# A change to a kernel

A Trainium2 kernel in raw Bass. Each change is traced through the code before it is run; then its result is given, and at the end why.

## The inputs

From the reference program:

~~~python
kernel_name = 'mk_decoder_postln_d1_seqx_r8_0ee990'
~~~

The reference program's inputs, by name, type and shape:

~~~text
x: float32 [8, 128, 128]
ctx_1024: float32 [8, 77, 128]
L0_attn_Wq: float32 [128, 128]
L0_attn_bq: float32 [128]
L0_attn_Wk: float32 [128, 128]
L0_attn_bk: float32 [128]
L0_attn_Wv: float32 [128, 128]
L0_attn_bv: float32 [128]
L0_attn_Wpos: float32 [128, 128]
L0_attn_Wout: float32 [128, 128]
L0_attn_bout: float32 [128]
L0_attn_u_bias: float32 [16, 8]
L0_attn_v_bias: float32 [16, 8]
L0_attn_ln_gamma: float32 [128]
L0_attn_ln_beta: float32 [128]
L0_ffn_Wr: float32 [128, 16]
L0_ffn_Wg: float32 [16, 128, 64]
L0_ffn_Wu: float32 [16, 128, 64]
L0_ffn_Wd: float32 [16, 64, 128]
L0_ffn_Sg: float32 [128, 128]
L0_ffn_Su: float32 [128, 128]
L0_ffn_Sd: float32 [128, 128]
~~~

## The kernel

This version passes the check below. Parts that the changes do not touch are left out, as marked.

~~~python
from contextlib import ExitStack
import concourse.bass as bass
from concourse import mybir
P = 128
ALU = mybir.AluOpType
ACT = mybir.ActivationFunctionType
AX = mybir.AxisListType.X
F32 = mybir.dt.float32
F32R = mybir.dt.float32r
F16 = mybir.dt.float16
BF16 = mybir.dt.bfloat16
U32 = mybir.dt.uint32
B, T, D = 8, 128, 128
S = 77
H, DH = 16, 8
E, F = 16, 64
HG = 4
NG = H // HG
PARTS = 4
POS = 2 * T
KPT = B * T + POS
CI = 16
NCH = T // CI
GL = 2
HF = NG // GL
UNITS = NCH * HF
SLOTS = 3
IH = 2
TI = T // IH
TM = B * T // P // IH
UH = UNITS // IH
UCOL = 2 * 512
BLK = 32
NBLK = UCOL // BLK
G = 2
GN = B // G
GT = GN * T
Q = 4
QN = B // Q
PAIRS = E // 2
HID = PAIRS + 1
EPS = 1e-5
VW = 2 * DH + 1
SC = DH ** -0.5
BIG = 1e30
SHARED = PAIRS
NK = G * HID
KEY_HI, KEY_LO, QUERY_HI, QUERY_LO = range(4)
JOBS = ([("table", 0, 0, 0), ("table", 0, 1, 0)]
# ... lines 50 to 54 left out
FIRST_JOBS, SECOND_JOBS = 10, 18
JOBS_DVE = [n for n in range(len(JOBS)) if n < FIRST_JOBS and n % 2 == 1]
JOBS_ACT = [n for n in range(len(JOBS)) if n not in JOBS_DVE]
CQ = TI // CI
PAIR_SLOTS = 3
def decoder_block(nc, x, ctx_n, ctx_t, w_proj, w_r, w_ffn, w_down, cols, rows, pos_emb, ident_d, sel_d, tie_d, out):
    es = ExitStack()
    with es:
        def sb(name, shape, dt):
            return es.enter_context(nc.sbuf_tensor(name, shape, dt))
        def sem(name):
            return es.enter_context(nc.semaphore(name))
        ps = es.enter_context(nc.psum_tensor("ps", [P, 8, 512], F32))
        x_sb = sb("x_sb", [P, B, D], F32)
        wp = sb("wp", [P, 5, D], F32)
        wr = sb("wr", [P, E], F32)
        cl = sb("cl", [P, 6], F32)
        rw = sb("rw", [P, 2, D], F32)
        pe_sb = sb("pe_sb", [P, POS], F32)
        i_warm = sb("i_warm", [P, 512], BF16)
        ident = sb("ident", [P, P], F32)
        st = sb("st", [P, B, 6], F32)
        mv = sb("mv", [P, B, 2], F32)
        ve = sb("ve", [P, B], F32)
        half = sb("half", [P, B], F32)
        rstd = sb("rstd", [P, B], F32)
        negm = sb("negm", [P, B], F32)
# ... lines 82 to 110 left out
        ph_f = ph[:, :, :, :, :].rearrange("p a h b t -> p (a h b t)").bitcast(F32)
        pl_f = pl[:, :, :, :, :].rearrange("p a h b t -> p (a h b t)").bitcast(F32)
        wf = ph_f[:, H * B * TI // 2:H * B * TI // 2 + 2 * HID * P].rearrange("p (n c) -> p n c", c=P)
        def per_tile(v):
            return v.rearrange("p (b c) -> p b c", b=B)
# ... lines 116 to 123 left out
        pr, key, s1, s2, cw, tie = (sb(n, [P, B, E], F32)[:, :, :] for n in ("pr", "key", "s1", "s2", "cw", "tie"))
        x2 = sb("x2", [P, B, D], F32)[:, :, :]
        moe_c = sb("moe_c", [P, 2 * UCOL], F32)
        p32 = moe_c[:, 0:2 * UCOL].rearrange("p (k n) -> p k n", k=2)
        wd = moe_c[:, 0:HID * D].rearrange("p (n c) -> p n c", n=HID)
        sel = moe_c[:, HID * D:HID * D + PAIRS * P // 2].bitcast(F16).rearrange("p (n c) -> p n c", n=PAIRS)
        cwT = sb("cwT", [P, B * T], F16)[:, :]
        th, ga, gu, cwr, hh = (ph_f[:, n * 3 * GT:(n + 1) * 3 * GT].rearrange("p (k t) -> p k t", k=3) for n in range(5))
        o_sb = per_tile(pl_f[:, 0:B * D])
        def unit(u):
            return ps[:, 2 * (u % SLOTS):2 * (u % SLOTS) + 2, :]
        def place_of(u):
            return CQ * (u // UH) + u % CQ, u // CQ % HF
        def batch_of(t, bl):
            return 2 * (t % TM) + bl
        def rows_of(bl):
            return slice(TI * bl, TI * (bl + 1))
        def pv_bank(t):
            return 6 + t % 2 if t < TM else (4, 5, 1, 3)[t - TM]
        def sems(*names):
            return [sem(n) for n in names]
        x_in = sems("x_in0", "x_in1")
        id_in, wp_in, pe_in, cl_in, rw_in, wf_in, wr_in = sems(
            "id_in", "wp_in", "pe_in", "cl_in", "rw_in", "wf_in", "wr_in")
        ctx_in, moe_in, out_done = sems("ctx_in", "moe_in", "out_done")
        cwT_zero, picks_set, copies_zero, copies_set, rep_ps, rep_act, rep_dve = sems(
            "cwT_zero", "picks_set", "copies_zero", "copies_set", "rep_ps", "rep_act", "rep_dve")
        q_in = [sem(f"q_in{n}") for n in range(PAIR_SLOTS)]
        dve_step, half_set, qd_zero, warm_set, consts_set = sems("dve_step", "half_set", "qd_zero", "warm_set", "consts_set")
        act_warm = sem("act_warm")
        negm_ready, off_ready = sems("negm_ready", "off_ready")
        var_ready, rstd_ready, xh_ready, xT_ps, xnT_ready, qb_ready = sems(
            "var_ready", "rstd_ready", "xh_ready", "xT_ps", "xnT_ready", "qb_ready")
# ... lines 157 to 165 left out
        z_ready, ctxu_ready = sems("z_ready", "ctxu_ready")
        x2_ready, x2T_ps, x2h_ready, x2T_ready, x2l_ready = sems(
            "x2_ready", "x2T_ps", "x2h_ready", "x2T_ready", "x2l_ready")
        lg_ps, lg_ready, pr_ready, cw_ready, cwT_ps, cwT_hi, cwT_ready = sems(
            "lg_ps", "lg_ready", "pr_ready", "cw_ready", "cwT_ps", "cwT_hi", "cwT_ready")
        gate_ps, up_ps, th_ready, ga_ready, gu_ready, cwr_ps, cwr_ready, hid_ready, y_tile, o_ready = sems(
            "gate_ps", "up_ps", "th_ready", "ga_ready", "gu_ready", "cwr_ps", "cwr_ready", "hid_ready", "y_tile",
            "o_ready")
        def steps(text):
            return [(w.rstrip("0123456789"), int(w[len(w.rstrip("0123456789")):])) for w in text.split()]
        PE_STEPS = steps("""
# ... lines 177 to 179 left out
            shift10 shift11 ctxT0 ctxT1 scores13 shift12 attn0 scores14 attn1 shift13 scores15 norm0 warm3 norm1
            cross0 cross1 shift14 warm2 probs0 warm5 shift15 mix0 probs1 warm6 mix1 warm5 pv4 pv5 next0 pv6 next1 pv7
            lg0 lg1 warm3 gate_up0 gate_up1 ctxT2 ctxT3 attn2 attn3 gate_up2 down0 cwT0 norm2 gate_up3 cross2 gate_up4
            norm3 cwr1 gate_up5 cross3 cwr2 probs2 down1 mix2 cwr3 gate_up6 down2 cwr4 probs3 down3 cwr5 mix3 next2
            gate_up7 cwr6 lg2 gate_up8 down4 next3 down5 lg3 cwr7 down6 cwr8 gate_up9 gate_up10 down7 cwT1 down8
            gate_up11 cwr10 down9 gate_up12 cwr11 down10 gate_up13 cwr12 down11 gate_up14 cwr13 gate_up15 cwr14 down12
            gate_up16 cwr15 gate_up17 cwr16 down13 down14 cwr17 down15 down16 down17""")
        ACT_STEPS = steps("""
            job10 job11 job12 job13 job14 job15 job16 job17 shift0 query1 shift1 shift2 job18 job19 shift3 job20 job21
            shift4 job22 job23 shift5 job24 job25 shift6 value0 shift7 value1 shift8 shift9 shift10 shift11 ctxT0
            ctxT1 shift12 shift13 attn0 attn1 norm0 norm1 cross0 shift14 probs0 cross1 shift15 probs1 mix0 mix1 next0
            next1 router0 gate_up0 gate_up1 ctxT2 ctxT3 gate_up2 attn2 cwT0 norm2 attn3 gate_up3 cross2 gate_up4 cwr1
            norm3 gate_up5 cwr2 probs2 cross3 cwr3 gate_up6 cwr4 probs3 mix2 cwr5 next2 gate_up7 cwr6 mix3 gate_up8
            next3 cwr7 router1 cwr8 gate_up9 gate_up10 cwT1 gate_up11 cwr10 gate_up12 cwr11 y0 gate_up13 cwr12 y1
            gate_up14 cwr13 gate_up15 cwr14 gate_up16 cwr15 gate_up17 cwr16 cwr17 y2 y3""")
        DVE_STEPS = steps("""
            scores0 scores1 scores2 query1 scores3 scores4 scores5 scores6 scores7 scores8 value0 scores9 value1
            scores10 pv0 pv1 scores11 pv2 pv3 scores12 scores13 attn0 attn1 scores14 cross0 scores15 cross1 mix0 mix1
            pv4 pv5 pv6 pv7 router0 pick0 hidden0 attn2 attn3 hidden1 hidden2 cwT0 cross2 hidden3 cross3 hidden4 mix2
            hidden5 hidden6 mix3 hidden7 hidden8 router1 pick1 hidden9 cwT1 hidden10 y0 hidden11 y1 hidden12 hidden13
            hidden14 hidden15 hidden16 hidden17 y2 y3""")
        POOL_STEPS = steps("""
            shift0 shift1 shift2 shift3 shift4 shift5 shift6 shift7 shift8 shift9 pv0 pv1 pv2 pv3 shift10 shift11
# ... lines 203 to 205 left out
        NORMS = [s for s in DVE_STEPS if s[0] in ("attn", "mix", "y")]
        def norm_no(stage, q):
            return Q + NORMS.index((stage, q))
        def mid(q):
            return 6 + q % 2
        def y_place(b):
            return (5, b * D) if b < GN else (6 + (b - GN) // QN, (b - GN) % QN * D)
        CW_BANK = 4
        WARM_BANK = 2
        def routed(k):
            return k % HID != 0
        def n_routed(k):
            return k - k // HID
        def job_bank(n):
            return (0, 1, 2, 5)[n % 4] if n < FIRST_JOBS else 6 + n % 2 if n < SECOND_JOBS else 7 - n % 2
        def wait_job(engine, n):
            mine, done = (JOBS_DVE, rep_dve) if n in JOBS_DVE else (JOBS_ACT, rep_act)
            engine.wait_ge(done, mine.index(n) + 1)
        def wait_jobs(engine, n):
            engine.wait_ge(rep_act, sum(m <= n for m in JOBS_ACT))
            engine.wait_ge(rep_dve, sum(m <= n for m in JOBS_DVE))
        def job_views(n):
            kind, part, g, s = JOBS[n]
            src = ps[:, job_bank(n), :]
            if kind == "table":
                return kp[:, 2 * g:2 * g + 2, B * T:KPT], src.rearrange("p (g t) -> p g t", g=2)
            if kind == "key":
                return kp[:, g, part * GT:(part + 1) * GT], src
            dst = q_dn[:, part, :, g, s, :]
            if s == 0:
                return dst.rearrange("p c (b i) -> p c b i", b=B), src.rearrange("p (b c i) -> p c b i", b=B, c=CQ)
            return dst.rearrange("p c (i b) -> p c i b", b=B), src.rearrange("p (b c i) -> p c i b", b=B, c=CQ)
        block = es.enter_context(nc.Block())
        @block.sync
        def _(sp):
            for g in range(G):
                sp.dma_start(x_sb[:, g * GN:(g + 1) * GN, :], x[:, g * GN:(g + 1) * GN, :]).then_inc(x_in[g], 16)
            sp.dma_start(rw[:, :, :], rows.partition_broadcast(P)).then_inc(rw_in, 16)
            sp.wait_ge(wp_in, 16)
            sp.dma_start(wf, w_ffn.rearrange("p (n c) -> p n c", c=P)).then_inc(wf_in, 16)
            sp.dma_start(wr[:, :], w_r).then_inc(wr_in, 16)
            def spread_q(pair):
                c, hf = place_of(2 * pair)
                ih, cq = divmod(c, CQ)
                slot = pair % PAIR_SLOTS
                if pair == 0:
                    sp.wait_ge(qd_zero, PAIR_SLOTS)
                if pair >= PAIR_SLOTS:
                    sp.wait_ge(scores, 2 * (pair - PAIR_SLOTS) + 2)
                last = max(n for n, job in enumerate(JOBS)
                           if job[0] == "query" and job[1] == ih and job[2] // GL == hf)
                wait_jobs(sp, last)
                for h in range(HG):
                    rows_h = slice(32 * h, 32 * h + 32)
                    sp.dma_start(qd[rows_h, slot, h].rearrange("p c g s t -> p c (g s t)"),
                                 q_dn[rows_h, ih, cq:cq + 2, GL * hf:GL * hf + GL].rearrange("p c g s t -> p c (g s t)")
                                 ).then_inc(q_in[slot], 16)
            for pair in range(UNITS // 2):
                spread_q(pair)
                if pair == UH // 2 + PAIR_SLOTS - 1:
                    sp.wait_ge(scores, UH)
                    sp.dma_start(ct, ctx_t.rearrange("p (b s) -> p b s", b=B)).then_inc(ctx_in, 16)
                    sp.dma_start(cn[0:S], ctx_n.rearrange("b s d -> s b d")).then_inc(ctx_in, 16)
            sp.dma_start(tie, tie_d.partition_broadcast(P)).then_inc(moe_in, 16)
            sp.wait_ge(p_lo, UNITS)
            sp.dma_start(sel[0:64], sel_d).then_inc(moe_in, 16)
            sp.dma_start(wd, w_down.rearrange("p (n c) -> p n c", c=D)).then_inc(moe_in, 16)
            for q in range(Q):
                sp.wait_ge(o_ready, q + 1)
                sp.dma_start(out[:, q * QN:(q + 1) * QN, :],
                             o_sb[:, q * QN:(q + 1) * QN, :]).then_inc(out_done, 16)
            sp.wait_ge(out_done, 16 * Q)
        @block.gpsimd
        def _(pool):
            nc.gpsimd.memset(half[:, :], -0.5).then_inc(half_set, 1)
            pool.wait_ge(half_set, 1)
            def power(n, q):
                pool.wait_ge(var_ready, n + 1)
                nc.gpsimd.tensor_tensor(rstd[:, q * QN:(q + 1) * QN], ve[:, q * QN:(q + 1) * QN],
                                        half[:, q * QN:(q + 1) * QN], ALU.pow).then_inc(rstd_ready, 1)
                pool.wait_ge(rstd_ready, n + 1)
                pool.wait_ge(negm_ready, n + 1)
                nc.gpsimd.tensor_tensor(off[:, q * QN:(q + 1) * QN], negm[:, q * QN:(q + 1) * QN],
                                        rstd[:, q * QN:(q + 1) * QN], ALU.mult).then_inc(off_ready, 1)
# ... lines 290 to 298 left out
            nc.gpsimd.memset(vp[:, :, :, VW - 1:VW], 1.0).then_inc(consts_set, 1)
            pool.wait_ge(consts_set, 3)
            pool.wait_ge(id_in, 16)
            for n in range(2):
                nc.gpsimd.tensor_copy(i2[n * 2 * BLK:(n + 1) * 2 * BLK, :], ident[0:2 * BLK, 0:2 * BLK]).then_inc(consts_set, 1)
                pool.wait_ge(consts_set, 4 + n)
            pool.wait_ge(wf_in, 16)
            nc.gpsimd.tensor_copy(wfh[:, :, :], wf).then_inc(wf_hi, 1)
            pool.wait_ge(wf_hi, 1)
            nc.gpsimd.tensor_tensor(wfl[:, :, :], wf, wfh[:, :, :].bitcast(F32), ALU.subtract).then_inc(wf_lo, 1)
            nc.gpsimd.memset(cwT[0:64], 0.0).then_inc(cwT_zero, 1)
            pool.wait_ge(xh_ready, Q)
            pool.wait_ge(bias_ready, 1)
            nc.gpsimd.tensor_tensor(x_sb[:, :, :], x_sb[:, :, :], rw[:, 1:2, :].broadcast_to([P, B, D]),
                                    ALU.add).then_inc(xb_ready, 1)
            def exp_rest(u):
                c, hf = place_of(u)
                pool.wait_ge(p_hi, u + 1)
                heads = slice(hf * GL * HG, (hf + 1) * GL * HG)
                ih, i0 = divmod(CI * c, TI)
                hi = ph[:, ih, heads, :, i0:i0 + CI].rearrange("p h b i -> p (h b) i")
                lo = pl[:, ih, heads, :, i0:i0 + CI].rearrange("p h b i -> p (h b) i")
                nc.gpsimd.tensor_tensor(lo, p32[:, u % 2, :].rearrange("p (n i) -> p n i", i=CI), hi,
                                        ALU.subtract).then_inc(p_lo, 1)
            def hidden(k):
                pool.wait_ge(gu_ready, k + 1)
                pool.wait_ge(cwr_ready, n_routed(k))
                if k >= 3:
                    pool.wait_ge(y_tile, GN * (k - 2))
                nc.gpsimd.tensor_tensor(hh[:, k % 3, :], gu[:, k % 3, :], cwr[:, k % 3, :], ALU.mult).then_inc(hid_ready, 1)
            for stage, n in POOL_STEPS:
                if stage == "shift":
                    exp_rest(n)
# ... lines 332 to 349 left out
        def _(act):
# ... lines 351 to 354 left out
            def split_hi(dst, src, bias=0.0):
                return nc.scalar.activation(dst, src, ACT.Identity, bias=bias)
# ... lines 357 to 369 left out
            def norm(n, q, dst, src, ready):
                act.wait_ge(off_ready, n + 1)
                for b in range(q * QN, (q + 1) * QN):
                    last = nc.scalar.activation(dst[:, b, :], src[:, b, :], ACT.Identity, bias=off[:, b:b + 1],
                                                scale=rstd[:, b:b + 1])
                last.then_inc(ready, 1)
# ... lines 376 to 387 left out
            def q_heads(ih):
                act.wait_ge(q_ps, ih + 1)
                for s in range(2):
                    split_hi(q_c[:, 0, ih, s, :], ps[:, 5 + ih, :], qb[:, s:s + 1]).then_inc(q_hi, 1)
            def copy_out(n):
                act.wait_ge(rep_ps, n + 1)
                dst, src = job_views(n)
                nc.scalar.copy(dst, src).then_inc(rep_act, 1)
# ... lines 396 to 404 left out
            def value_heads(g):
                act.wait_ge(v_ps, g + 1)
                split_hi(vp[:, g * GN:(g + 1) * GN, :, 0:DH].rearrange("p b h d -> p (b h) d"),
                         ps[:, (7, 6)[g], :].rearrange("p (n d) -> p n d", d=DH)).then_inc(v_hi, 1)
# ... lines 409 to 422 left out
            def evacuate(dst, q, ready, done, parts=P):
                act.wait_ge(ready, q + 1)
                nc.scalar.copy(dst[0:parts, q * QN:(q + 1) * QN, :],
                               ps[0:parts, mid(q), 0:QN * T].rearrange("p (b t) -> p b t", b=QN)).then_inc(done, 1)
            for stage, n in ACT_STEPS:
# ... lines 428 to 458 left out
                elif stage == "router":
                    act.wait_ge(lg_ready, n + 1)
                    nc.scalar.activation(pr[:, n * GN:(n + 1) * GN], pr[:, n * GN:(n + 1) * GN], ACT.Exp).then_inc(pr_ready, 1)
                elif stage == "gate_up":
                    act.wait_ge(gate_ps, n + 1)
                    if n >= 3:
                        act.wait_ge(ga_ready, n - 2)
                    nc.scalar.activation(th[:, n % 3, :], ps[:, n % 2, :], ACT.Tanh, scale=0.5).then_inc(th_ready, 1)
                elif stage == "cwT":
                    act.wait_ge(cwT_zero, 1)
                    act.wait_ge(cwT_ps, n + 1)
                    nc.scalar.copy(cwT[0:E, n * GT:(n + 1) * GT], ps[0:E, 7, :]).then_inc(cwT_hi, 1)
                elif stage == "cwr" and routed(n):
                    act.wait_ge(cwr_ps, n_routed(n))
                    if n >= 4:
                        act.wait_ge(hid_ready, n - 2)
                    nc.scalar.copy(cwr[:, n % 3, :], ps[:, CW_BANK, :]).then_inc(cwr_ready, 1)
        @block.vector
        def _(dve):
            nc.vector.memset(i_warm[:, :], 1.0).then_inc(warm_set, 1)
            nc.vector.memset(qd[:, 2].rearrange("p h c g s t -> p (h c g s t)").bitcast(U32), 0).then_inc(qd_zero, 1)
            steps = [0]
            def link(ins):
                steps[0] += 1
                ins.then_inc(dve_step, 1)
                dve.wait_ge(dve_step, steps[0])
            def quarter(v, q):
                return v[:, q * QN:(q + 1) * QN]
            def group(v, g):
                return v[:, g * GN:(g + 1) * GN]
            def stats(src, q):
                for b in range(q * QN, (q + 1) * QN):
                    last = nc.vector.bn_stats(st[:, b, :], src[:, b, :])
                link(last)
                for b in range(q * QN, (q + 1) * QN):
                    last = nc.vector.bn_aggr(mv[:, b, :], st[:, b, :])
                link(last)
                nc.vector.tensor_scalar_add(quarter(ve, q), quarter(mv, q)[:, :, 1], EPS).then_inc(var_ready, 1)
                nc.vector.tensor_scalar(quarter(negm, q), quarter(mv, q)[:, :, 0], -1.0, None, ALU.mult).then_inc(negm_ready, 1)
            for q in range(Q):
                dve.wait_ge(x_in[q // 2], 16)
                stats(x_sb, q)
            dve.wait_ge(cl_in, 16)
            for s in range(2):
                nc.vector.tensor_tensor(qb[:, s:s + 1], cl[:, 0:1], cl[:, 2 + s:3 + s], ALU.add).then_inc(qb_ready, 1)
            dve.wait_ge(kp_hi, 1)
            nc.vector.tensor_tensor(kp_c[:, 1, B * T:KPT], ps[:, 2, 0:POS], kp_c[:, 0, B * T:KPT],
                                    ALU.subtract).then_inc(kp_lo, 1)
            def q_rests(ih):
                dve.wait_ge(q_hi, 2 * ih + 2)
                for s in range(2):
                    nc.vector.scalar_tensor_tensor(out=q_c[:, 1, ih, s, :], in0=ps[:, 5 + ih, :],
                                                   scalar=qb[:, s:s + 1], in1=q_c[:, 0, ih, s, :],
                                                   op0=ALU.add, op1=ALU.subtract).then_inc(q_lo, 1)
# ... lines 513 to 519 left out
            def copy_out(n):
                dve.wait_ge(rep_ps, n + 1)
                dst, src = job_views(n)
                nc.vector.tensor_copy(dst, src).then_inc(rep_dve, 1)
# ... lines 524 to 528 left out
            def value_rest(g):
                dve.wait_ge(v_hi, g + 1)
                nc.vector.tensor_tensor(group(vp, g)[:, :, :, DH:2 * DH].rearrange("p b h d -> p (b h) d"),
                                        ps[:, (7, 6)[g], :].rearrange("p (n d) -> p n d", d=DH),
                                        group(vp, g)[:, :, :, 0:DH].rearrange("p b h d -> p (b h) d"),
                                        ALU.subtract).then_inc(v_lo, 1)
            dve.wait_ge(consts_set, 5)
            def maxima(u):
                m = u % 2
                dve.wait_ge(scores, u + 1)
                link(nc.vector.tensor_reduce(pm[:, m, 0, :], unit(u).rearrange("p k (n c) -> p (k n) c", c=BLK), AX,
                                             ALU.max, apply_transpose=True))
                for q in range(1, 4):
                    last = nc.vector.tensor_reduce(pm[0:BLK, m, q, :],
                                                   pm[BLK * q:BLK * (q + 1), m, 0, :].rearrange("p (n o) -> p n o", o=1),
                                                   AX, ALU.max)
                link(last)
                merged = pm[0:BLK, m, :, :].rearrange("p q (j k) -> p k j q", k=2)
                if u >= 2:
                    dve.wait_ge(shifted, u - 1)
                for k in range(2):
                    last = nc.vector.tensor_reduce(nmf[BLK * k:BLK * (k + 1), m, :], merged[:, k], AX, ALU.max, negate=True)
                link(last)
                nc.vector.tensor_tensor(nmf[2 * BLK:P, m, :], nmf[0:2 * BLK, m, :], nm_top[0:2 * BLK, m, :],
                                        ALU.subtract).then_inc(shift_ready, 1)
            def attention_out(t):
                dve.wait_ge(pv_ps, t + 1)
                heads = ps[:, pv_bank(t), 0:H * VW].rearrange("p (h w) -> p h w", w=VW)
                nc.vector.reciprocal(rec[:, t, :], heads[:, :, VW - 1])
                nc.vector.tensor_reduce(ctxv[:, t], heads[:, :, 0:2 * DH].rearrange("p h (k d) -> p h d k", k=2), AX,
                                        ALU.add).then_inc(ctxu_ready, 1)
            def spread(v, g):
                return r8[:, v, g * GN:(g + 1) * GN].rearrange("p (b o) -> p b o", o=1).broadcast_to([P, GN, E])
            def scalar_of(v, g):
                return r8[:, v, g * GN:(g + 1) * GN]
            def pick(g):
                dve.wait_ge(pr_ready, g + 1)
                p_g, key_g, s1_g, s2_g, tie_g, cw_g = (group(v, g) for v in (pr, key, s1, s2, tie, cw))
                nc.vector.tensor_reduce(scalar_of(4, g), p_g, AX, ALU.add)
                link(nc.vector.tensor_reduce(scalar_of(5, g), p_g, AX, ALU.max))
                nc.vector.reciprocal(scalar_of(6, g), scalar_of(4, g))
                link(nc.vector.tensor_tensor(key_g, p_g, spread(5, g), ALU.is_equal))
                nc.vector.tensor_tensor(cw_g, p_g, spread(6, g), ALU.mult)
                link(nc.vector.tensor_tensor(key_g, key_g, tie_g, ALU.mult))
                link(nc.vector.tensor_reduce(scalar_of(7, g), key_g, AX, ALU.max))
                link(nc.vector.tensor_tensor(s1_g, key_g, spread(7, g), ALU.is_equal))
                link(nc.vector.scalar_tensor_tensor(out=s2_g, in0=s1_g, scalar=-BIG, in1=p_g, op0=ALU.mult, op1=ALU.add))
                link(nc.vector.tensor_reduce(scalar_of(8, g), s2_g, AX, ALU.max))
                link(nc.vector.tensor_tensor(key_g, s2_g, spread(8, g), ALU.is_equal))
                link(nc.vector.tensor_tensor(key_g, key_g, tie_g, ALU.mult))
                link(nc.vector.tensor_reduce(scalar_of(9, g), key_g, AX, ALU.max))
                link(nc.vector.tensor_tensor(s2_g, key_g, spread(9, g), ALU.is_equal))
                link(nc.vector.tensor_tensor(s1_g, s1_g, s2_g, ALU.add))
                nc.vector.tensor_tensor(cw_g, s1_g, cw_g, ALU.mult).then_inc(cw_ready, 1)
            def hidden(k):
                m = k % 3
                dve.wait_ge(th_ready, k + 1)
                nc.vector.scalar_tensor_tensor(out=ga[:, m, :], in0=th[:, m, :], scalar=1.0, in1=ps[:, k % 2, :],
                                               op0=ALU.add, op1=ALU.mult).then_inc(ga_ready, 1)
                dve.wait_ge(ga_ready, k + 1)
                dve.wait_ge(up_ps, k + 1)
                if k >= 3:
                    dve.wait_ge(hid_ready, k - 2)
                nc.vector.tensor_tensor(gu[:, m, :], ga[:, m, :], ps[:, 2 + k % 2, :], ALU.mult).then_inc(gu_ready, 1)
                if not routed(k):
                    dve.wait_ge(gu_ready, k + 1)
                    if k >= 3:
                        dve.wait_ge(y_tile, GN * (k - 2))
                        dve.wait_ge(hid_ready, k)
                    nc.vector.tensor_scalar(hh[:, m, :], gu[:, m, :], 0.5, None, ALU.mult).then_inc(hid_ready, 1)
            for stage, n in DVE_STEPS:
                if stage == "scores":
                    maxima(n)
# ... lines 602 to 632 left out
                elif stage == "router":
                    dve.wait_ge(lg_ps, 2 * n + 2)
                    for q in (2 * n, 2 * n + 1):
                        logits = ps[:, mid(q), 0:QN * E].rearrange("p (b e) -> p b e", b=QN)
                        link(nc.vector.tensor_reduce(r8[:, 3, q * QN:(q + 1) * QN], logits, AX, ALU.max))
                        last = nc.vector.tensor_tensor(quarter(pr, q), logits,
                                                       r8[:, 3, q * QN:(q + 1) * QN].rearrange("p (b o) -> p b o", o=1)
                                                       .broadcast_to([P, QN, E]), ALU.subtract)
                    last.then_inc(lg_ready, 1)
                elif stage == "pick":
                    dve.wait_ge(moe_in, 48)
                    pick(n)
                elif stage == "cwT":
                    dve.wait_ge(cwT_hi, n + 1)
                    nc.vector.tensor_tensor(cwT[32:32 + E, n * GT:(n + 1) * GT], ps[0:E, 7, :],
                                            cwT[0:E, n * GT:(n + 1) * GT], ALU.subtract).then_inc(cwT_ready, 1)
                elif stage == "hidden":
                    hidden(n)
                elif stage == "y":
                    dve.wait_ge(y_tile, GN * (HID * (n // 2 + 1) - 1) + (QN if n == 2 else GN))
                    bank, col = y_place(n * QN)
                    nc.vector.tensor_tensor(quarter(z, n), ps[:, bank, col:col + QN * D]
                                            .rearrange("p (b c) -> p b c", b=QN), quarter(x2, n),
                                            ALU.add).then_inc(z_ready, 1)
                    dve.wait_ge(z_ready, norm_no(stage, n) - Q + 1)
                    stats(z, n)
        @block.tensor
        def _(pe):
            def mm(o, w, r, start, stop):
                return nc.tensor.matmul(o, w, r, start=start, stop=stop, skip_group_check=True)
# ... lines 663 to 715 left out
            def value(g):
                if g == 0:
                    wait_job(pe, len(JOBS) - 2)
                else:
                    wait_job(pe, len(JOBS) - 1)
                for j in range(GN):
                    b = g * GN + j
                    last = mm(ps[:, (7, 6)[g], j * D:(j + 1) * D], xnT[:, b * T:(b + 1) * T], wp[:, 3, :], j == 0, True)
                last.then_inc(v_ps, 1)
# ... lines 725 to 738 left out
            def unit_shift(u):
                pe.wait_ge(shift_ready, u + 1)
                for n in range(NBLK // 2):
                    last = mm(unit(u)[:, n // 8, (n % 8) * 2 * BLK:(n % 8 + 1) * 2 * BLK],
                              nm_top[:, u % 2, n:n + 1].to_broadcast([P, P]), i2[:, :], False, True)
                last.then_inc(shifted, 1)
            pe.wait_ge(consts_set, 5)
            def transposes(q, src, ready, count, done, parts=P):
                pe.wait_ge(ready, count)
                for j in range(QN):
                    last = nc.tensor.transpose(ps[0:parts, mid(q), j * T:(j + 1) * T], src(q * QN + j), ident[:, :])
                last.then_inc(done, 1)
            def products(q, width, pair, done):
                for j in range(QN):
                    w, r = pair(q * QN + j)
                    last = mm(ps[:, mid(q), j * width:(j + 1) * width], w, r, j == 0, True)
                last.then_inc(done, 1)
            def half_products(q, width, pair, done):
                for j in range(QN):
                    for bl in range(2):
                        w, r = pair(q * QN + j, bl)
                        last = mm(ps[rows_of(bl), mid(q), j * width:(j + 1) * width], w, r, j == 0, True)
                last.then_inc(done, 1)
            def attention(t):
                ih = t // TM
                for h in range(H):
                    m = (h % NG) * HG + h // NG
                    for part, stop in ((ph, False), (pl, True)):
                        for bl in range(2):
                            b = batch_of(t, bl)
                            last = mm(ps[rows_of(bl), pv_bank(t), h * VW:(h + 1) * VW], part[:, ih, m, b, :], vp[:, b, h, :],
                                      h == 0 and not stop, stop)
                last.then_inc(pv_ps, 1)
            def tile_of(k):
                return k % HID - 1 if routed(k) else SHARED
            def tokens(k):
                return slice(k // HID * GT, (k // HID + 1) * GT)
            def gate_up(k):
                if k == 1:
                    pe.wait_ge(ctxu_ready, 2 * TM)
                if k % HID == 0:
                    pe.wait_ge(wf_lo, 1)
                    pe.wait_ge(x2l_ready, Q // 2 * (k // HID + 1))
                for part, bank, read, done in ((0, k % 2, ga_ready, gate_ps), (1, 2 + k % 2, gu_ready, up_ps)):
                    if k >= 2:
                        pe.wait_ge(read, k - 1)
                    w = 2 * tile_of(k) + part
                    mm(ps[:, bank, :], wfh[:, w, :], x2l[:, tokens(k)], True, False)
                    mm(ps[:, bank, :], wfl[:, w, :], x2h[:, tokens(k)], False, False)
                    mm(ps[:, bank, :], wfh[:, w, :], x2h[:, tokens(k)], False, True).then_inc(done, 1)
            read_by = {"ctxT": lambda q: (ctxT_ready, q + 1), "attn": lambda q: (z_ready, norm_no("attn", q) - Q + 1),
                       "norm": lambda q: (x1T_ready, q + 1), "cross": lambda q: (p2_ready, QN * (q + 1)),
# ... lines 791 to 793 left out
            for stage, n in PE_STEPS:
# ... lines 795 to 855 left out
                elif stage == "cwT":
                    pe.wait_ge(cw_ready, n + 1)
                    for j in range(GN):
                        last = nc.tensor.transpose(ps[0:E, 7, j * T:(j + 1) * T], cw[:, n * GN + j, :], ident[:, :])
                    last.then_inc(cwT_ps, 1)
                elif stage == "cwr" and routed(n):
                    pe.wait_ge(cwT_ready, n // HID + 1)
                    if n_routed(n) >= 2:
                        pe.wait_ge(cwr_ready, n_routed(n) - 1)
                    mm(ps[:, CW_BANK, :], sel[0:64, tile_of(n), :], cwT[0:64, tokens(n)], True, True).then_inc(cwr_ps, 1)
                elif stage == "down":
                    pe.wait_ge(moe_in, 48)
                    pe.wait_ge(hid_ready, n + 1)
                    for j in range(GN):
                        bank, col = y_place(n // HID * GN + j)
                        mm(ps[:, bank, col:col + D], hh[:, n % 3, j * T:(j + 1) * T], wd[:, tile_of(n), :],
                           not routed(n) and col == 0, n % HID == HID - 1).then_inc(y_tile, 1)
def kernel(**inputs):
    import math
# ... lines 875 to 877 left out
    def a(name):
        return np.asarray(inputs[name])
    def grouped(w):
        return w.reshape((HG, NG, DH, -1)).transpose(0, 2, 1, 3).reshape(w.shape)
    L = "L0_attn_"
    w_proj = np.concatenate([grouped(a(L + "Wq")).T, grouped(a(L + "Wk")).T, grouped(a(L + "Wpos")).T,
                             a(L + "Wv").T, a(L + "Wout").T], axis=1)
    cols = np.stack([grouped(a(L + "bq")), grouped(a(L + "bk")), grouped(a(L + "u_bias").reshape(D)),
                     grouped(a(L + "v_bias").reshape(D)), a(L + "ln_gamma"), a(L + "ln_beta")], axis=1)
    rows = np.stack([a(L + "bv"), a(L + "bout")])[None]
# ... lines 888 to 891 left out
    w_ffn = np.stack([gate, upw], axis=2).reshape(D, 2 * HID * P)
    wdn = np.concatenate([a("L0_ffn_Wd").reshape(PAIRS, 2 * F, D), a("L0_ffn_Sd")[None]], axis=0)
    w_down = wdn.transpose(1, 0, 2).reshape(P, HID * D)
# ... lines 895 to 898 left out
    pos = np.zeros((D, POS), np.float32)
    pos[0::2, :2 * T - 1] = np.sin(ang).T
    pos[1::2, :2 * T - 1] = np.cos(ang).T
    sel = np.zeros((64, PAIRS, P), np.float16)
    for e in range(E):
        for base in (0, 32):
            sel[base + e, e // 2, (e % 2) * F:(e % 2 + 1) * F] = 0.5
    tie = np.tile((E - np.arange(E)).astype(np.float32), (1, B, 1))
    data = {
        "x": a("x").reshape(TM, 2, IH, TI, D).transpose(1, 3, 2, 0, 4).reshape(P, B, D), "ctx_n": ctx, "ctx_t": ctx.transpose(2, 0, 1).reshape(D, B * S), "w_proj": w_proj,
        "w_r": a("L0_ffn_Wr"), "w_ffn": w_ffn, "w_down": w_down, "cols": cols, "rows": rows, "pos_emb": pos,
        "ident_d": np.eye(P, dtype=np.float32), "sel_d": sel, "tie_d": tie,
    }
    nc = bacc.Bacc("TRN2", target_bir_lowering=False, num_devices=1)
    arrays, args = {}, []
    for name, value in data.items():
        value = np.ascontiguousarray(value)
        arrays[f"in_{name}"] = value
        args.append(nc.dram_tensor(f"in_{name}", value.shape, mybir.dt.from_np(value.dtype), kind="ExternalInput").ap())
    out = nc.dram_tensor("out_0", (P, B, D), F32, kind="ExternalOutput").ap()
    decoder_block(nc, *args, out)
    r = run_bass_kernel_spmd(nc, [arrays], core_ids=[0])
    return r.results[0]["out_0"].reshape(2, TI, IH, TM, D).transpose(3, 0, 2, 1, 4).reshape(B, T, D)
~~~

## The check

Each version is built for the chip and then run in the instruction-level simulator with its race detector on. The run must end, and the outputs must be finite and agree with the reference within bounds. A version can fail by a data race, a semaphore race, a deadlock, NaN or inf, wrong values, a read of memory that it has not written, or a refusal by the build. The simulator fills memory that was never written with NaN and refuses most reads of bytes that still belong to an earlier tile.

## Change 1, to the kernel above

~~~diff
--- before.py
+++ after.py
@@ -57,6 +57,7 @@
 JOBS_ACT = [n for n in range(len(JOBS)) if n not in JOBS_DVE]
 CQ = TI // CI
 PAIR_SLOTS = 3
+CW_SLOTS = 6
 def decoder_block(nc, x, ctx_n, ctx_t, w_proj, w_r, w_ffn, w_down, cols, rows, pos_emb, ident_d, sel_d, tie_d, out):
     es = ExitStack()
     with es:
@@ -65,6 +66,7 @@
         def sem(name):
             return es.enter_context(nc.semaphore(name))
         ps = es.enter_context(nc.psum_tensor("ps", [P, 8, 512], F32))
+        cw_d = nc.dram_tensor("cw_d", (E, B * T), F32).ap()
         x_sb = sb("x_sb", [P, B, D], F32)
         wp = sb("wp", [P, 5, D], F32)
         wr = sb("wr", [P, E], F32)
@@ -74,7 +76,7 @@
         i_warm = sb("i_warm", [P, 512], BF16)
         ident = sb("ident", [P, P], F32)
         st = sb("st", [P, B, 6], F32)
-        mv = sb("mv", [P, B, 2], F32)
+        mv = sb("mv", [P, B, 3], F32)
         ve = sb("ve", [P, B], F32)
         half = sb("half", [P, B], F32)
         rstd = sb("rstd", [P, B], F32)
@@ -126,9 +128,9 @@
         moe_c = sb("moe_c", [P, 2 * UCOL], F32)
         p32 = moe_c[:, 0:2 * UCOL].rearrange("p (k n) -> p k n", k=2)
         wd = moe_c[:, 0:HID * D].rearrange("p (n c) -> p n c", n=HID)
-        sel = moe_c[:, HID * D:HID * D + PAIRS * P // 2].bitcast(F16).rearrange("p (n c) -> p n c", n=PAIRS)
-        cwT = sb("cwT", [P, B * T], F16)[:, :]
-        th, ga, gu, cwr, hh = (ph_f[:, n * 3 * GT:(n + 1) * 3 * GT].rearrange("p (k t) -> p k t", k=3) for n in range(5))
+        cwT = sb("cwT", [E, B * T], F32)[:, :]
+        th, ga, gu, hh = (ph_f[:, n * 3 * GT:(n + 1) * 3 * GT].rearrange("p (k t) -> p k t", k=3) for n in range(4))
+        cwr = pl_f[:, B * D:B * D + CW_SLOTS * GT].rearrange("p (k t) -> p k t", k=CW_SLOTS)
         o_sb = per_tile(pl_f[:, 0:B * D])
         def unit(u):
             return ps[:, 2 * (u % SLOTS):2 * (u % SLOTS) + 2, :]
@@ -146,8 +148,10 @@
         id_in, wp_in, pe_in, cl_in, rw_in, wf_in, wr_in = sems(
             "id_in", "wp_in", "pe_in", "cl_in", "rw_in", "wf_in", "wr_in")
         ctx_in, moe_in, out_done = sems("ctx_in", "moe_in", "out_done")
-        cwT_zero, picks_set, copies_zero, copies_set, rep_ps, rep_act, rep_dve = sems(
-            "cwT_zero", "picks_set", "copies_zero", "copies_set", "rep_ps", "rep_act", "rep_dve")
+        cw_out = sem("cw_out")
+        cw_in = [sem(f"cw_in{n}") for n in range(CW_SLOTS)]
+        picks_set, copies_zero, copies_set, rep_ps, rep_act, rep_dve = sems(
+            "picks_set", "copies_zero", "copies_set", "rep_ps", "rep_act", "rep_dve")
         q_in = [sem(f"q_in{n}") for n in range(PAIR_SLOTS)]
         dve_step, half_set, qd_zero, warm_set, consts_set = sems("dve_step", "half_set", "qd_zero", "warm_set", "consts_set")
         act_warm = sem("act_warm")
@@ -166,10 +170,10 @@
         z_ready, ctxu_ready = sems("z_ready", "ctxu_ready")
         x2_ready, x2T_ps, x2h_ready, x2T_ready, x2l_ready = sems(
             "x2_ready", "x2T_ps", "x2h_ready", "x2T_ready", "x2l_ready")
-        lg_ps, lg_ready, pr_ready, cw_ready, cwT_ps, cwT_hi, cwT_ready = sems(
-            "lg_ps", "lg_ready", "pr_ready", "cw_ready", "cwT_ps", "cwT_hi", "cwT_ready")
-        gate_ps, up_ps, th_ready, ga_ready, gu_ready, cwr_ps, cwr_ready, hid_ready, y_tile, o_ready = sems(
-            "gate_ps", "up_ps", "th_ready", "ga_ready", "gu_ready", "cwr_ps", "cwr_ready", "hid_ready", "y_tile",
+        lg_ps, lg_ready, pr_ready, cw_ready, cwT_ps, cwT_ready = sems(
+            "lg_ps", "lg_ready", "pr_ready", "cw_ready", "cwT_ps", "cwT_ready")
+        gate_ps, up_ps, th_ready, ga_ready, gu_ready, hid_ready, y_tile, o_ready = sems(
+            "gate_ps", "up_ps", "th_ready", "ga_ready", "gu_ready", "hid_ready", "y_tile",
             "o_ready")
         def steps(text):
             return [(w.rstrip("0123456789"), int(w[len(w.rstrip("0123456789")):])) for w in text.split()]
@@ -180,23 +184,23 @@
             shift10 shift11 ctxT0 ctxT1 scores13 shift12 attn0 scores14 attn1 shift13 scores15 norm0 warm3 norm1
             cross0 cross1 shift14 warm2 probs0 warm5 shift15 mix0 probs1 warm6 mix1 warm5 pv4 pv5 next0 pv6 next1 pv7
             lg0 lg1 warm3 gate_up0 gate_up1 ctxT2 ctxT3 attn2 attn3 gate_up2 down0 cwT0 norm2 gate_up3 cross2 gate_up4
-            norm3 cwr1 gate_up5 cross3 cwr2 probs2 down1 mix2 cwr3 gate_up6 down2 cwr4 probs3 down3 cwr5 mix3 next2
-            gate_up7 cwr6 lg2 gate_up8 down4 next3 down5 lg3 cwr7 down6 cwr8 gate_up9 gate_up10 down7 cwT1 down8
-            gate_up11 cwr10 down9 gate_up12 cwr11 down10 gate_up13 cwr12 down11 gate_up14 cwr13 gate_up15 cwr14 down12
-            gate_up16 cwr15 gate_up17 cwr16 down13 down14 cwr17 down15 down16 down17""")
+            norm3 gate_up5 cross3 probs2 down1 mix2 gate_up6 down2 probs3 down3 mix3 next2
+            gate_up7 lg2 gate_up8 down4 next3 down5 lg3 down6 gate_up9 gate_up10 down7 cwT1 down8
+            gate_up11 down9 gate_up12 down10 gate_up13 down11 gate_up14 gate_up15 down12
+            gate_up16 gate_up17 down13 down14 down15 down16 down17""")
         ACT_STEPS = steps("""
             job10 job11 job12 job13 job14 job15 job16 job17 shift0 query1 shift1 shift2 job18 job19 shift3 job20 job21
             shift4 job22 job23 shift5 job24 job25 shift6 value0 shift7 value1 shift8 shift9 shift10 shift11 ctxT0
             ctxT1 shift12 shift13 attn0 attn1 norm0 norm1 cross0 shift14 probs0 cross1 shift15 probs1 mix0 mix1 next0
-            next1 router0 gate_up0 gate_up1 ctxT2 ctxT3 gate_up2 attn2 cwT0 norm2 attn3 gate_up3 cross2 gate_up4 cwr1
-            norm3 gate_up5 cwr2 probs2 cross3 cwr3 gate_up6 cwr4 probs3 mix2 cwr5 next2 gate_up7 cwr6 mix3 gate_up8
-            next3 cwr7 router1 cwr8 gate_up9 gate_up10 cwT1 gate_up11 cwr10 gate_up12 cwr11 y0 gate_up13 cwr12 y1
-            gate_up14 cwr13 gate_up15 cwr14 gate_up16 cwr15 gate_up17 cwr16 cwr17 y2 y3""")
+            next1 router0 gate_up0 gate_up1 ctxT2 ctxT3 gate_up2 attn2 cwT0 norm2 attn3 gate_up3 cross2 gate_up4
+            norm3 gate_up5 probs2 cross3 gate_up6 probs3 mix2 next2 gate_up7 mix3 gate_up8
+            next3 router1 gate_up9 gate_up10 cwT1 gate_up11 gate_up12 y0 gate_up13 y1
+            gate_up14 gate_up15 gate_up16 gate_up17 y2 y3""")
         DVE_STEPS = steps("""
             scores0 scores1 scores2 query1 scores3 scores4 scores5 scores6 scores7 scores8 value0 scores9 value1
             scores10 pv0 pv1 scores11 pv2 pv3 scores12 scores13 attn0 attn1 scores14 cross0 scores15 cross1 mix0 mix1
-            pv4 pv5 pv6 pv7 router0 pick0 hidden0 attn2 attn3 hidden1 hidden2 cwT0 cross2 hidden3 cross3 hidden4 mix2
-            hidden5 hidden6 mix3 hidden7 hidden8 router1 pick1 hidden9 cwT1 hidden10 y0 hidden11 y1 hidden12 hidden13
+            pv4 pv5 pv6 pv7 router0 pick0 hidden0 attn2 attn3 hidden1 hidden2 cross2 hidden3 cross3 hidden4 mix2
+            hidden5 hidden6 mix3 hidden7 hidden8 router1 pick1 hidden9 hidden10 y0 hidden11 y1 hidden12 hidden13
             hidden14 hidden15 hidden16 hidden17 y2 y3""")
         POOL_STEPS = steps("""
             shift0 shift1 shift2 shift3 shift4 shift5 shift6 shift7 shift8 shift9 pv0 pv1 pv2 pv3 shift10 shift11
@@ -209,13 +213,14 @@
         def mid(q):
             return 6 + q % 2
         def y_place(b):
-            return (5, b * D) if b < GN else (6 + (b - GN) // QN, (b - GN) % QN * D)
-        CW_BANK = 4
+            return (5, b * D) if b < GN else ((4, 6)[(b - GN) // QN], (b - GN) % QN * D)
         WARM_BANK = 2
         def routed(k):
             return k % HID != 0
         def n_routed(k):
             return k - k // HID
+        def step_of(n):
+            return n // PAIRS * HID + n % PAIRS + 1
         def job_bank(n):
             return (0, 1, 2, 5)[n % 4] if n < FIRST_JOBS else 6 + n % 2 if n < SECOND_JOBS else 7 - n % 2
         def wait_job(engine, n):
@@ -268,8 +273,19 @@
                     sp.dma_start(cn[0:S], ctx_n.rearrange("b s d -> s b d")).then_inc(ctx_in, 16)
             sp.dma_start(tie, tie_d.partition_broadcast(P)).then_inc(moe_in, 16)
             sp.wait_ge(p_lo, UNITS)
-            sp.dma_start(sel[0:64], sel_d).then_inc(moe_in, 16)
             sp.dma_start(wd, w_down.rearrange("p (n c) -> p n c", c=D)).then_inc(moe_in, 16)
+            for g in range(G):
+                toks = slice(g * GT, (g + 1) * GT)
+                sp.wait_ge(cwT_ready, g + 1)
+                sp.dma_start(cw_d[:, toks], cwT[:, toks]).then_inc(cw_out, 16)
+                sp.wait_ge(cw_out, 16 * (g + 1))
+                for m in range(PAIRS):
+                    n = g * PAIRS + m
+                    if n >= CW_SLOTS:
+                        sp.wait_ge(hid_ready, step_of(n - CW_SLOTS) + 1)
+                    for e in range(2):
+                        sp.dma_start(cwr[F * e:F * (e + 1), n % CW_SLOTS, :],
+                                     cw_d[2 * m + e:2 * m + e + 1, toks].partition_broadcast(F)).then_inc(cw_in[n % CW_SLOTS], 16)
             for q in range(Q):
                 sp.wait_ge(o_ready, q + 1)
                 sp.dma_start(out[:, q * QN:(q + 1) * QN, :],
@@ -306,7 +322,6 @@
             nc.gpsimd.tensor_copy(wfh[:, :, :], wf).then_inc(wf_hi, 1)
             pool.wait_ge(wf_hi, 1)
             nc.gpsimd.tensor_tensor(wfl[:, :, :], wf, wfh[:, :, :].bitcast(F32), ALU.subtract).then_inc(wf_lo, 1)
-            nc.gpsimd.memset(cwT[0:64], 0.0).then_inc(cwT_zero, 1)
             pool.wait_ge(xh_ready, Q)
             pool.wait_ge(bias_ready, 1)
             nc.gpsimd.tensor_tensor(x_sb[:, :, :], x_sb[:, :, :], rw[:, 1:2, :].broadcast_to([P, B, D]),
@@ -321,11 +336,13 @@
                 nc.gpsimd.tensor_tensor(lo, p32[:, u % 2, :].rearrange("p (n i) -> p n i", i=CI), hi,
                                         ALU.subtract).then_inc(p_lo, 1)
             def hidden(k):
-                pool.wait_ge(gu_ready, k + 1)
-                pool.wait_ge(cwr_ready, n_routed(k))
+                pool.wait_ge(gu_ready, n_routed(k))
+                n = n_routed(k) - 1
+                pool.wait_ge(cw_in[n % CW_SLOTS], 32 * (n // CW_SLOTS + 1))
                 if k >= 3:
                     pool.wait_ge(y_tile, GN * (k - 2))
-                nc.gpsimd.tensor_tensor(hh[:, k % 3, :], gu[:, k % 3, :], cwr[:, k % 3, :], ALU.mult).then_inc(hid_ready, 1)
+                nc.gpsimd.tensor_tensor(hh[:, k % 3, :], gu[:, k % 3, :], cwr[:, n % CW_SLOTS, :],
+                                        ALU.mult).then_inc(hid_ready, 1)
             for stage, n in POOL_STEPS:
                 if stage == "shift":
                     exp_rest(n)
@@ -465,14 +482,8 @@
                         act.wait_ge(ga_ready, n - 2)
                     nc.scalar.activation(th[:, n % 3, :], ps[:, n % 2, :], ACT.Tanh, scale=0.5).then_inc(th_ready, 1)
                 elif stage == "cwT":
-                    act.wait_ge(cwT_zero, 1)
                     act.wait_ge(cwT_ps, n + 1)
-                    nc.scalar.copy(cwT[0:E, n * GT:(n + 1) * GT], ps[0:E, 7, :]).then_inc(cwT_hi, 1)
-                elif stage == "cwr" and routed(n):
-                    act.wait_ge(cwr_ps, n_routed(n))
-                    if n >= 4:
-                        act.wait_ge(hid_ready, n - 2)
-                    nc.scalar.copy(cwr[:, n % 3, :], ps[:, CW_BANK, :]).then_inc(cwr_ready, 1)
+                    nc.scalar.copy(cwT[:, n * GT:(n + 1) * GT], ps[0:E, 7, :]).then_inc(cwT_ready, 1)
         @block.vector
         def _(dve):
             nc.vector.memset(i_warm[:, :], 1.0).then_inc(warm_set, 1)
@@ -491,10 +502,12 @@
                     last = nc.vector.bn_stats(st[:, b, :], src[:, b, :])
                 link(last)
                 for b in range(q * QN, (q + 1) * QN):
-                    last = nc.vector.bn_aggr(mv[:, b, :], st[:, b, :])
+                    last = nc.vector.bn_aggr(mv[:, b, 0:2], st[:, b, :])
                 link(last)
-                nc.vector.tensor_scalar_add(quarter(ve, q), quarter(mv, q)[:, :, 1], EPS).then_inc(var_ready, 1)
-                nc.vector.tensor_scalar(quarter(negm, q), quarter(mv, q)[:, :, 0], -1.0, None, ALU.mult).then_inc(negm_ready, 1)
+                nc.vector.tensor_reduce(quarter(ve, q), quarter(mv, q)[:, :, 1:3], AX, ALU.add).then_inc(var_ready, 1)
+                nc.vector.tensor_reduce(quarter(negm, q), quarter(mv, q)[:, :, 0:1], AX, ALU.add,
+                                        negate=True).then_inc(negm_ready, 1)
+            link(nc.vector.memset(mv[:, :, 2:3], EPS))
             for q in range(Q):
                 dve.wait_ge(x_in[q // 2], 16)
                 stats(x_sb, q)
@@ -589,13 +602,15 @@
                 dve.wait_ge(up_ps, k + 1)
                 if k >= 3:
                     dve.wait_ge(hid_ready, k - 2)
-                nc.vector.tensor_tensor(gu[:, m, :], ga[:, m, :], ps[:, 2 + k % 2, :], ALU.mult).then_inc(gu_ready, 1)
-                if not routed(k):
-                    dve.wait_ge(gu_ready, k + 1)
+                if routed(k):
+                    dst, done = gu, gu_ready
+                else:
+                    dst, done = hh, hid_ready
                     if k >= 3:
                         dve.wait_ge(y_tile, GN * (k - 2))
                         dve.wait_ge(hid_ready, k)
-                    nc.vector.tensor_scalar(hh[:, m, :], gu[:, m, :], 0.5, None, ALU.mult).then_inc(hid_ready, 1)
+                nc.vector.scalar_tensor_tensor(out=dst[:, m, :], in0=ga[:, m, :], scalar=0.5, in1=ps[:, 2 + k % 2, :],
+                                               op0=ALU.mult, op1=ALU.mult).then_inc(done, 1)
             for stage, n in DVE_STEPS:
                 if stage == "scores":
                     maxima(n)
@@ -640,12 +655,8 @@
                                                        .broadcast_to([P, QN, E]), ALU.subtract)
                     last.then_inc(lg_ready, 1)
                 elif stage == "pick":
-                    dve.wait_ge(moe_in, 48)
+                    dve.wait_ge(moe_in, 32)
                     pick(n)
-                elif stage == "cwT":
-                    dve.wait_ge(cwT_hi, n + 1)
-                    nc.vector.tensor_tensor(cwT[32:32 + E, n * GT:(n + 1) * GT], ps[0:E, 7, :],
-                                            cwT[0:E, n * GT:(n + 1) * GT], ALU.subtract).then_inc(cwT_ready, 1)
                 elif stage == "hidden":
                     hidden(n)
                 elif stage == "y":
@@ -779,9 +790,13 @@
                 if k % HID == 0:
                     pe.wait_ge(wf_lo, 1)
                     pe.wait_ge(x2l_ready, Q // 2 * (k // HID + 1))
-                for part, bank, read, done in ((0, k % 2, ga_ready, gate_ps), (1, 2 + k % 2, gu_ready, up_ps)):
-                    if k >= 2:
-                        pe.wait_ge(read, k - 1)
+                for part, bank, done in ((0, k % 2, gate_ps), (1, 2 + k % 2, up_ps)):
+                    if k >= 2 and part == 0:
+                        pe.wait_ge(ga_ready, k - 1)
+                    elif k >= 2 and routed(k - 2):
+                        pe.wait_ge(gu_ready, n_routed(k - 2))
+                    elif k >= 2:
+                        pe.wait_ge(hid_ready, k - 1)
                     w = 2 * tile_of(k) + part
                     mm(ps[:, bank, :], wfh[:, w, :], x2l[:, tokens(k)], True, False)
                     mm(ps[:, bank, :], wfl[:, w, :], x2h[:, tokens(k)], False, False)
@@ -858,14 +873,11 @@
                     for j in range(GN):
                         last = nc.tensor.transpose(ps[0:E, 7, j * T:(j + 1) * T], cw[:, n * GN + j, :], ident[:, :])
                     last.then_inc(cwT_ps, 1)
-                elif stage == "cwr" and routed(n):
-                    pe.wait_ge(cwT_ready, n // HID + 1)
-                    if n_routed(n) >= 2:
-                        pe.wait_ge(cwr_ready, n_routed(n) - 1)
-                    mm(ps[:, CW_BANK, :], sel[0:64, tile_of(n), :], cwT[0:64, tokens(n)], True, True).then_inc(cwr_ps, 1)
                 elif stage == "down":
-                    pe.wait_ge(moe_in, 48)
+                    pe.wait_ge(moe_in, 32)
                     pe.wait_ge(hid_ready, n + 1)
+                    if n == HID:
+                        pe.wait_ge(*reader[6])
                     for j in range(GN):
                         bank, col = y_place(n // HID * GN + j)
                         mm(ps[:, bank, col:col + D], hh[:, n % 3, j * T:(j + 1) * T], wd[:, tile_of(n), :],
~~~

### Trace

1. The hunks in order.
 - `CW_SLOTS = 6`; new DRAM tensor `cw_d` (16 x 1024, F32).
 - `mv` grows from 2 to 3 columns.
 - `sel` is dropped; `cwT` becomes F32 [16, 1024]; `th, ga, gu, hh` sit at n = 0..3 of `ph_f`; `cwr` moves to `pl_f` columns 1024 to 1024+6*512 = 4096.
 - Semaphores `cw_out` and `cw_in0..5` are added; `cwT_zero`, `cwT_hi`, `cwr_ps`, `cwr_ready` go.
 - Step lists lose every `cwr` and the DVE `cwT`.
 - `y_place` uses banks 4 and 6 for the second group; `step_of` is new.
 - SP writes `cw_d` and broadcasts it back. Pool `hidden` waits `cw_in`. ACT `cwT` signals `cwT_ready`.
 - `stats` uses reduces with an EPS column. DVE `hidden` fuses the 0.5.
 - `gate_up` and `down` waits change; `moe_in` thresholds become 32.

2. Sizes. GT = 4*128 = 512, HID = 33.

3. Correction to step 2: PAIRS = E // 2 = 8 with E = 16, so HID = 9, and NK = 18. `ph_f` has H*B*TI/2 = 16*8*64/2 = 4096 F32 columns per half, 8192 in all. `pl_f` follows the same shape, as `pl[:, :, :, :, :]` has the same five axes. `th, ga, gu, hh` cover columns 0 to 6144. `wf` begins at 4096 and holds 2*9*128 = 2304 columns, to 6400; it is read by Pool for `wfh` and `wfl` at the start, and the old layout reached 7680. `cwr` ends at 4096 of `pl_f`: the ih = 0 half exactly. `o_sb` takes 0 to 1024, disjoint.

4. Is `pl` ih = 0 still being read when SP writes `cwr`? Readers are `attention(t)` for t < TM = 4 (TM = 1024/128/2 = 4). SP waits `cwT_ready`, which follows ACT `cwT0`, `cwT_ps`, then PE `cwT0`. PE issues `cwT0` after `pv7`. The transpose waits `cw_ready`, after `pick0`, which follows DVE `pv4..pv7`; those wait `pv_ps` to 8. All attention reads are complete. Pool writes of `pl` are covered by `p_lo >= UNITS`. Closed through semaphores.

5. Do `th..hh` in `ph_f` overlap later attention? ih = 1 of `ph` starts at 4096, so `hh` (4608 to 6144) lies there, as does `gu` from 3072 to 4608. `gu` slot 2 is 4096 to 4608. First writer of `hh` is now DVE `hidden0`, after DVE `pv7` waited `pv_ps`. Pool reads of `ph` end by `p_lo` 16, which PE attention needed before `pv_ps` 8. ACT `th0` covers 0 to 512, in ih = 0, gated by `gate_ps`; the old offset is the same. `gate_up1` waits `ctxu_ready` 8, so `th1` follows it. Closed.

6. `stats`. `link(memset(mv[:, :, 2:3], EPS))` completes first. `bn_aggr` writes 0:2 only. `quarter(mv, q)[:, :, 1:3]` is [P, 2, 2]; the reduce over X gives var + EPS in [P, 2]. The second reduces [P, 2, 1] with `negate=True`, giving -mean; existing code reduces a trailing axis of size 1 in `maxima`, and uses `negate=True` there with max. With ALU.add the negation is of the output, -mean. Are `ve` and `negm` WAR-safe across quarters? The Pool readers are those of the former writes, and `norm_no` ordering is unchanged. Fp32 accumulation is not low precision. Closed.

7. DVE `hidden(k)`. Formerly `gu = ga*up` and Pool multiplied by `cwr` carrying sel's 0.5. Now `gu = 0.5*ga*up`, and `cwr` carries unscaled weights. The product matches. For k = 0 and 9, `hh = 0.5*ga*up`, as before. `gu_ready` counts only routed steps: Pool waits `n_routed(k)`; k = 1: 1-0 = 1; k = 8: 8; k = 10: 10-1 = 9; k = 17: 16. Right.

8. `gu` reuse: DVE at k waits `hid_ready >= k-2`, i.e. steps up to k-3 done. `hid_ready` is incremented by Pool (routed) and DVE (shared). Can they mix? At k = 9 DVE waits `hid_ready` 9, so Pool's k = 8 is in. Pool k = 10 waits `gu_ready` 9, issued by DVE after hidden9 issue; does it imply hidden9's `hid_ready` increment? DVE's k = 10 `gu` follows hidden9 in the same in-order engine, and DVE k = 10 waits `ga_ready` 11 in between; that ga instruction follows hidden9's. Completion there is by queue. For k = 0 the same: hidden0 is followed by ga1, then a wait on it, then gu1. The Trainium skill calls ScalarE/VectorE queues strict FIFO and describes a DRAIN before the next op, so hidden9's increment precedes gu10's. A wait that Pool could otherwise meet early is the question: does the race detector see hidden0's increment before Pool's k = 1? Increments on one engine's compute instructions complete in program order, and `gu_ready` carries them. Formerly the DVE increment of `hid_ready` at k = 0 likewise preceded gu1. Closed.

9. PE `gate_up(k)` up bank. k = 2: k-2 = 0 not routed, `hid_ready >= 1`, hidden0. k = 3: `gu_ready >= 1`. k = 11: k-2 = 9, `hid_ready >= 10`; ninth-and-before plus hidden9. k = 12: n_routed(10) = 9. Right. Gate: `ga_ready >= k-1`, with ga increments every step.

10. Deadlock through `hid_ready`: PE order `... down6 gate_up9 gate_up10 down7 cwT1 down8 gate_up11`. Hidden9 needs `hid_ready` 9 and `y_tile >= 4*7 = 28`, i.e. down0..down6: issued before. Pool hidden8 needs `y_tile` 24 and `cw_in`. DVE order: `hidden8 router1 pick1 hidden9 hidden10`. PE `cwT1` waits `cw_ready` 2 from pick1, before hidden9. Group-1 cw DMA then. DVE hidden10 needs `hid_ready` 8. PE down8 needs `hid_ready` 9: step 8 uses n = 7, slot 1.

11. SP loop. g = 0: n = 0..5 free; n = 6 waits `hid_ready >= step_of(0)+1 = 2`; n = 7 waits step_of(1)+1 = 3. g = 1: n = 8 waits step_of(2)+1 = 4; n = 13 waits step_of(7)+1 = 9; n = 14 waits step_of(8)+1 = 8//8*9+0+1+1 = 11; n = 15 waits 12. `cw_in` waits: n = 6: 32*2 = 64. Pairs e = 0, 1 both add 16, so 32 per fill. Can a second fill's increments meet the first's wait? The refill waits `hid_ready` past its reader, which had passed the 32. Closed. `cw_out` is waited at 16(g+1) before reading DRAM. Rows `2m+e` land on partitions 64e..64e+63, the same as `sel`'s e//2, (e%2)*F map. `o_ready` waits come after the loop on SP: `y0` reads only group 0, so out is later but acyclic; `y0` writes `o_sb` without needing SP's output stores.

12. `moe_in`: `tie` and `wd` give 32; SP waits `p_lo` between. DVE and PE wait 32, so both. `wd` lies in `moe_c` with `p32`; `p_lo >= 16` means Pool finished. Closed.

13. Bank 4. `y_place(4..5)` gives (4, 0/128), b = 6, 7 gives (6, 0/128). Previously `cwr` used 4. Before that, bank 4 is `pv_bank(4)` and unit slots, read by DVE `pv4` before `ctxu_ready` 8, waited by PE at `gate_up1`. Closed. Bank 6 is `mid` of even q, last used by `lg2`; DVE router1 reads it. Bank 7 was used by y 6, 7; now `cwT1` in bank 7 needs no guard against y. Does `cwT1` itself wait for `lg3`'s bank 7 read? `cw_ready` 2 follows router1. Good.

14. `down` with n == HID = 9: `pe.wait_ge(*reader[6])`. `reader` is set in lines left out (beside `read_by`); its keys look to be mid banks with tuples as `read_by` returns. The last user of bank 6 is `lg2`. `down9` is after pick1 anyway via `cwT1`. Start flag: `not routed(n) and col == 0`: bank 4 col 0 and bank 6 col 0, each once; other columns find bits clear. `y2` waits `4*(17)+2 = 70`, both bank-4 tiles, while PE still writes bank 6: separate banks, and this is what the split of (4, 6) serves. `y3` waits 72.

15. DVE `y0` waits `y_tile` 36, PE then writes bank 4 and 6, y0 reads 5. Fine. Semaphore count falls by four and rises by seven, 3 more; the total is in partly omitted lines.

16. SBUF: `mv` grows 32 bytes; `cwT` grows from 2048 to 4096 bytes per partition, as the allocator reserves them on all 128. That is 2080 bytes more.

17. SP DMA legality: partition_broadcast from a one-row DRAM slice has precedent in `tie_d`, whose leading dim is 1. ACT `cwT` copy reads bank 7 [16, 512] into F32. DVE `scalar_tensor_tensor` takes one PSUM input. `cwT` group 1 writes other columns than SP's first read.

18. Precision improves: F32 weights replace the F16 split. The riskiest new access is the `cwr` refill over `pl_f` slots, closed by `hid_ready >= step_of(n-6)+1` and by `pv_ps` through `cw_ready`. The remaining doubt is the unseen `reader` and totals. No printed line yields a failure; the forecast is a pass.

Verdict before the run: it passes the check (chance of passing: 80 in 100).

### Result

The version passed the check.

## Why change 1 passed

A near version failed with a data race:

~~~text
PsumBankConflict: PSUM bank conflict (core 0): PE WRITE(ps) and the earlier Activation READ(ps) both use PSUM bank 7, partitions 0-31, and nothing orders them: the earlier instruction is Activation instruction #144 and engine PE is only synchronized with Activation instructions through #142.
Prior Instruction I-668 : ACT TensorCopy wait:S[cwT_ps]>=2 out=[dt.float32@cwT_set+512:[[1024, 16], [1, 512]]] in=[dt.float32@ps_set+3584:[[4096, 16], [1, 512]]]  update:S[cwT_ready]++1
[cut]
~~~

From that version to this one (the hunks that bear on the fault; 4 others are left out):

~~~diff
--- before.py
+++ after.py
@@ -213,5 +214,5 @@
             return 6 + q % 2
         def y_place(b):
-            return (5, b * D) if b < GN else (6 + (b - GN) // QN, (b - GN) % QN * D)
+            return (5, b * D) if b < GN else ((4, 6)[(b - GN) // QN], (b - GN) % QN * D)
         WARM_BANK = 2
         def routed(k):
@@ -876,4 +877,6 @@
                     pe.wait_ge(moe_in, 32)
                     pe.wait_ge(hid_ready, n + 1)
+                    if n == HID:
+                        pe.wait_ge(*reader[6])
                     for j in range(GN):
                         bank, col = y_place(n // HID * GN + j)
~~~

The fragile place is PSUM bank 7 after `cwT1`. PE transposes group 1's weights there and ACT reads them with the copy that increments `cwT_ready`. The starting kernel then wrote bank 7 from `down9` on, for b = 6 and 7. It was protected by `cwr10`, whose `pe.wait_ge(cwT_ready, n // HID + 1)` waited for 2 before `down9`. The change deletes that step, and only SP now waits for `cwT_ready` to reach 2.

The near version lost the wait but kept `6 + (b - GN) // QN`. Its message names ACT's read of `ps_set+3584` (7*512, bank 7) with `cwT_ps>=2`, unordered with a PE write. The message does not print that write; it is likely `down9`, b = 6. The message supplies the deciding rule: both use bank 7, partitions 0-31, and nothing orders them.

Here `(4, 6)[(b - GN) // QN]` puts b = 4, 5 in bank 4 and b = 6, 7 in bank 6, so no later PE write meets that read. Bank 4 is free: `cwr` no longer uses it, and `gate_up1` waits `ctxu_ready` for 8, after DVE read `pv4`. Bank 6 last held `lg2`; `cwT1` waits `cw_ready` for 2, which follows `router1` and `pick1`. The added `reader[6]` wait rests on unprinted lines, but this printed chain already orders the reuse.

The trace in hindsight. The forecast was right. Step 13 decided it: "now `cwT1` in bank 7 needs no guard against y". It did not record that the deleted `cwr10` had supplied that guard.

Step 14 is false in "this is what the split of (4, 6) serves": banks 6 and 7 also kept `y2` and `y3` apart, and the move serves to leave bank 7. Step 2's "HID = 33" is false; it is 8+1 = 9, as step 3 corrected. Step 5's "as does `gu` from 3072 to 4608" is false as well: `ih` = 1 of `ph` starts at 4096, so only slot 2 of `gu`, 4096 to 4608, lies there, as that step's next sentence shows.

Step 5's `p_lo` claim about attention, step 14's `reader` and step 15's semaphore total rested on left-out lines. The result settles, for the simulator, that the build accepts the semaphores and DMAs and that `reader[6]` resolves. Step 8 drew increment order from FIFO and DRAIN; the pass reports no race there, while the chip is not run.

To carry over. When a change deletes a matmul step, list the waits that went with it and check each PSUM bank the same engine writes later against other engines' reads that those waits had ordered.
